# A change to a kernel

A Trainium2 kernel in raw Bass. Each change is traced through the code before it is run; then its result is given, and at the end why.

## The inputs

From the reference program:

~~~python
kernel_name = 'mk_adaln_d2_jaxref_r8_0a7223'
~~~

The reference program's inputs, by name, type and shape:

~~~text
L0_attn_x: float32 [4, 512, 256]
L0_attn_Wq: float32 [256, 256]
L0_attn_Wkv: float32 [32, 256]
L0_attn_Wo: float32 [256, 256]
L0_ffn_router_weight: float32 [64, 256]
L0_ffn_router_bias: float32 [64]
L0_ffn_expert_bias: float32 [64, 256]
L0_c: float32 [4, 256]
L0_wmod: float32 [256, 1536]
L1_attn_Wq: float32 [2048, 256]
L1_attn_Wk: float32 [2048, 256]
L1_attn_Wv: float32 [2048, 256]
L1_attn_Wo: float32 [256, 2048]
L1_attn_gq: float32 [128]
L1_attn_gk: float32 [128]
L1_ffn_lut: float32 [16]
L1_ffn_gate_idx: int32 [688, 256]
L1_ffn_up_idx: int32 [688, 256]
L1_ffn_down_idx: int32 [256, 688]
L1_c: float32 [4, 256]
L1_wmod: float32 [256, 1536]
~~~

## The kernel

This version passes the check below. Parts that the changes do not touch are left out, as marked.

~~~python
from contextlib import ExitStack
import concourse.bass as bass
from concourse import mybir
F32 = mybir.dt.float32
F32R = mybir.dt.float32r
BF16 = mybir.dt.bfloat16
I32 = mybir.dt.int32
ALU = mybir.AluOpType
ACT = mybir.ActivationFunctionType
AX = mybir.AxisListType
P = 128
NB = 4
SEQ = 512
QT = SEQ // P
D = 256
KT = D // P
NH = 16
HD0 = 16
HD1 = 128
HG = 4
NG = NH // HG
ITEMS = HG * QT
ITEMS0 = NH * QT
NE = 64
TOPK = 8
INTER = 688
MT = -(-INTER // P)
LAST = INTER - (MT - 1) * P
LUT = 16
NMOD = 6
SA, CA, GA, SB, CB, GB = range(NMOD)
LATER_MODS = ((0, 1), (0, 2), (1, 0), (1, 1), (1, 2))
NEWTON = 3
NORM_PARTS = 11 + NEWTON
EPS = 1e-5
NEG = -1e30
Q_SLOT = (0, 0, 0, 1, 1, 2)
K_SLOT = (0, 1, 2, 0, 1, 0)
SLOTS = len(Q_SLOT)
SHIFT = SLOTS * HD0
TURN = 23
VALUE = TURN + 2
AFTER = VALUE + 2
VW = 32
LAG1 = 3
SCORE_BANKS = (3, 4, 2)
ORDER = (0, 3, 1, 2)
class Chain:
    def __init__(self, eng, sem):
        self.eng, self.sem, self.base, self.n = eng, sem, 0, 0
    def begin(self, base):
        self.base, self.n = base, 0
    def mark(self, ins):
        self.n += 1
        ins.then_inc(self.sem, 1)
    def wait(self):
        self.eng.wait_ge(self.sem, self.base + self.n)
    def step(self, ins):
        self.mark(ins)
        self.wait()
def rsqrt_seed(dve, ch, y, t, v):
    ch.step(dve.tensor_scalar(t.bitcast(I32), v.bitcast(I32), 1, None, ALU.arith_shift_right))
    ch.mark(dve.tensor_scalar(y.bitcast(I32), t.bitcast(I32), -1.0, float(0x5F3759DF), ALU.mult, ALU.add))
def rsqrt_newton(dve, ch, y, t, v):
    ch.wait()
    ch.step(dve.tensor_tensor(t, y, y, ALU.mult))
    ch.step(dve.scalar_tensor_tensor(out=t, in0=t, scalar=-0.5, in1=v, op0=ALU.mult, op1=ALU.mult))
    ch.mark(dve.scalar_tensor_tensor(out=y, in0=t, scalar=1.5, in1=y, op0=ALU.add, op1=ALU.mult))
def at_step(n, lag, b, new, old):
    if n >= lag:
        return (n - lag, b) if new else (None, None)
    return (n - lag + ITEMS0, b - 1) if old else (None, None)
def f32(ap):
    return ap.bitcast(F32)
def build(nc, a, out):
    x_v = a["x"].rearrange("b (t p) d -> p (b t) d", p=P)
    out_v = out.rearrange("b (t p) d -> p (b t) d", p=P)
    q_parts = nc.dram_tensor("q_parts", (3, D, NB * SEQ), BF16).ap()
    h1_saved = nc.dram_tensor("h1_saved", (NB, P, 2 * KT * SEQ), F32).ap()
    wffn_saved = nc.dram_tensor("wffn_saved", (P, 2 * KT * INTER + MT * D), F32).ap()
    with ExitStack() as top:
        sems = {}
        def sem(name):
            if name not in sems:
                sems[name] = top.enter_context(nc.semaphore(name))
            return sems[name]
        def sb(stack, name, shape, dt=F32):
            return stack.enter_context(nc.sbuf_tensor(name, shape, dt))
        bank = [top.enter_context(nc.psum_tensor(f"bank{i}", [P, 512], F32)) for i in range(8)]
        x = sb(top, "x", [P, NB * QT, D])
        mod1 = sb(top, "mod1", [P, NB, NMOD, D])
        identf = sb(top, "identf", [P, P])
        identb = sb(top, "identb", [P, P], BF16)
        maskb = sb(top, "maskb", [P, P], BF16)
        maskT = sb(top, "maskT", [P, P], BF16)
        pad = sb(top, "pad", [P, 96])
        hN = sb(top, "hN", [P, QT, D])
        hH = sb(top, "hH", [P, KT, SEQ], F32R)
        hL = sb(top, "hL", [P, KT, SEQ], F32R)
        gqk = sb(top, "gqk", [P, 3])
        stats = sb(top, "stats", [P, QT, 6])
        mv = sb(top, "mv", [P, QT, 2])
        sm = sb(top, "sm", [P, 4, 2 * ITEMS])
        negmax = sb(top, "negmax", [P, ITEMS0])
        sums = sb(top, "sums", [P, ITEMS0])
        rsum = sb(top, "rsum", [P, ITEMS0])
        probs = sb(top, "probs", [P, 4, SEQ])
        ytmp = sb(top, "ytmp", [P, 2, D])
        s0 = ExitStack()
        wmod = sb(s0, "wmod", [P, 2, KT, NMOD * D])
        qhi = sb(s0, "qhi", [P, 2, SEQ], BF16)
        qmi = sb(s0, "qmi", [P, 2, SEQ], BF16)
        qlo = sb(s0, "qlo", [P, 2, SEQ], BF16)
        cB = sb(s0, "cB", [P, 2, KT, 1, P])
        qst = sb(s0, "qst", [P, NH * SEQ], BF16)
        mod = [sb(s0, "mod0", [P, NB, NMOD, D]), mod1]
        cT = sb(s0, "cT", [P, 2, KT, NB])
        sc = sb(s0, "sc", [P, 2, KT, NB])
        ones = sb(s0, "ones", [P, P])
        cB0 = sb(s0, "cB0", [P, KT, NB, P])
        W0N = D + P + HD0 + D + NE
        w0 = sb(s0, "w0", [P, KT, W0N])
        w0H = sb(s0, "w0H", [P, KT, W0N], F32R)
        w0L = sb(s0, "w0L", [P, KT, W0N], F32R)
        WQ, WK, WV, WO, WR = (slice(o, o + n) for o, n in
                              ((0, D), (D, P), (D + P, HD0), (D + P + HD0, D), (2 * D + P + HD0, NE)))
        ebias = sb(s0, "ebias", [NE, D])
# ... lines 128 to 130 left out
        nmr = sb(s0, "nmr", [P, HG, QT])
        q32 = probs[:, 0:KT, :]
        sgn = hN[:, 0:2, :]
        kst = sb(s0, "kst", [P, NB * SEQ], BF16)
# ... lines 135 to 181 left out
        def xb(b, t, n=1):
            return x[:, bass.ds(b * QT + t, n), :]
        def modb(l, b, c):
            return mod[l][:, bass.ds(b, 1), c, :]
        def mm3(pe, o, wH, wL, mH, mL, start, stop):
            pe.matmul(o, wL, mH, start=start, stop=False)
            pe.matmul(o, wH, mL, start=False, stop=False)
            return pe.matmul(o, wH, mH, start=False, stop=stop)
        class Norm:
            def __init__(self, name, layer, c, s):
                self.layer, self.c, self.s = layer, c, s
                self.h, self.tp, self.hi, self.lo = (sem(f"{name}_{w}") for w in ("h", "tp", "hi", "lo"))
            def dve(self, dve, ch, b, r):
                for part in range(NORM_PARTS):
                    self.dve_part(part, dve, ch, b, r)
            def dve_part(self, part, dve, ch, b, r, high=hH, low=hL):
# ... lines 198 to 217 left out
                elif part < 6 + NEWTON:
                    ch.wait()
                    for i in range(QT)[half(part - 4 - NEWTON)]:
                        last = dve.tensor_scalar(hN[:, i, :], xb(b, i), mv[:, i, 0:1], sm[:, 2, i:i + 1],
                                                 ALU.subtract, ALU.mult)
                    ch.mark(last)
                elif part < 8 + NEWTON:
                    ch.wait()
                    h = hN[:, half(part - 6 - NEWTON), :]
                    ch.mark(dve.tensor_tensor(h, h, m.to_broadcast([P, QT // 2, D]), ALU.mult))
                elif part < 10 + NEWTON:
                    ch.wait()
# ... lines 230 to 237 left out
            def act(self, act, r, free, high=hH):
                free()
                for k in range(KT):
                    act.wait_ge(self.tp, r * KT + k + 1)
                    act.activation(high[:, k, :], bank[6 + k][:, :], ACT.Copy).then_inc(self.hi, 1)
            def pe(self, pe, r):
                pe.wait_ge(self.h, (r + 1) * 2)
                for k in range(KT):
                    for t in range(QT):
                        last = pe.transpose(bank[6 + k][:, t * P:(t + 1) * P], hN[:, t, k * P:(k + 1) * P],
                                            identf[:, :])
                    last.then_inc(self.tp, 1)
            def wait_ready(self, pe, r):
                pe.wait_ge(self.lo, (r + 1) * KT)
# ... lines 252 to 278 left out
        tr_pe, tr_act = sem("qkT_pe"), sem("qkT_ready")
        s1_pe, max1, exp1, nrm1, t1_pe, ev1, pv1, o1_hi, o1_lo, y1_pe, x1_add = map(
            sem, ("scores1", "max1", "exp1", "normed1", "turned1", "pT1_ready", "pv1", "o1_hi", "o1_lo",
                  "y1_pe", "x1_added"))
        rsum0, y2_gated = sem("rsum0"), sem("y2_gated")
        y1_gated, rsum1 = sem("y1_gated"), sem("rsum1")
        f_loaded, f_zero, f_hi, f_lo = map(sem, ("f_loaded", "f_zero", "f_hi", "f_lo"))
        gu_pe, f_silu, f_h, f_hhi, f_hlo, y2_pe, x2_add, stored = map(
            sem, ("gateup_pe", "silu", "f_h", "f_h_hi", "f_h_lo", "y2_pe", "x2_added", "stored"))
        carriers = [0]
        def vector_carrier(dve):
            dve.memset(pad[:, carriers[0]:carriers[0] + 1], 0.0)
            carriers[0] += 1
        def tensor_carrier(pe, o):
            pe.matmul(o, identb[:, :], identb[:, :], start=True, stop=True)
# ... lines 294 to 317 left out
            def load_q(b, g):
                for s, part in enumerate(Q_SLOT):
                    sp.dma_start(qst[s * HD0:(s + 1) * HD0, g * HG * SEQ:(g + 1) * HG * SEQ].rearrange("d (h t) -> d h t", h=HG),
                                 q_parts[part].rearrange("(h d) t -> d h t", d=HD0)[:, g * HG:(g + 1) * HG, bass.ds(b * SEQ, SEQ)]
                                 ).then_inc(q_loaded[g], 16)
# ... lines 323 to 328 left out
            def load_w1(g):
                sp.dma_start(wg[:, :, :], a["wqkv"][g].rearrange("p (k n) -> p k n", k=3 * KT)).then_inc(w1_loaded, 16)
                sp.dma_start(wo[:, :, :], a["wo1"][g].rearrange("(h p) n -> p h n", p=P)).then_inc(w1_loaded, 16)
            def load_h1(b):
                sp.dma_start(f32(hH[:, :, :]).rearrange("p k t -> p (k t)"), h1_saved[b, :, 0:KT * SEQ]).then_inc(h1_loaded, 16)
                sp.dma_start(f32(hL[:, :, :]).rearrange("p k t -> p (k t)"), h1_saved[b, :, KT * SEQ:]).then_inc(h1_loaded, 16)
# ... lines 335 to 340 left out
            def load_later_h1(g):
                with sp.Fori(1, NB) as b:
                    sp.wait_ge(p1_pe, (g * NB + b) * 3 * QT)
                    load_h1(b)
# ... lines 345 to 357 left out
        def _(pool):
# ... lines 359 to 373 left out
            def link(ins):
                n[0] += 1
                ins.then_inc(gat, 1)
                pool.wait_ge(gat, n[0])
# ... lines 378 to 384 left out
            for i, (src, rows, o, cols, at) in enumerate(jobs):
# ... lines 386 to 395 left out
                for j in range(LUT):
                    link(pool.tensor_scalar(tmp if j else acc, part, float(j), lut[0:rows, j:j + 1],
                                            ALU.is_equal, ALU.mult))
                    if j:
                        link(pool.tensor_tensor(acc, acc, tmp, ALU.add))
# ... lines 401 to 423 left out
        def _(act):
            act.wait_ge(loaded_c, 16)
            act.activation(sc[:, :, :, :], cT[:, :, :, :], ACT.Silu).then_inc(silu_c, 1)
            def copy_mod(u, o, l, b, c):
                act.wait_ge(mod_pe, u + 1)
                for j in range(2):
                    last = act.activation(mod[l][:, b, 2 * c + j, :], o[:, j * D:(j + 1) * D], ACT.Copy,
                                          bias=1.0 if 2 * c + j in (CA, CB) else 0.0)
                last.then_inc(mod_done, 1)
# ... lines 433 to 487 left out
            def split_w1(g):
                act.wait_ge(w1_loaded, (g + 1) * 32)
                act.wait_ge(p1_pe, g * NB * 3 * QT)
                for c in range(3 * KT):
                    act.activation(wgH[:, c, :], wg[:, c, :], ACT.Copy).then_inc(w1_hi, 1)
                act.wait_ge(y1_pe, g * NB * 2)
                for c in range(HG):
                    act.activation(woH[:, c, :], wo[:, c, :], ACT.Copy).then_inc(w1_hi, 1)
            def steps0(b, scores=False, values=False, after=False, end=False):
                for n in range(ITEMS0):
                    for t in range(QT):
                        i, batch = at_step(n, 4 + t, b, scores, values)
                        if i is not None and i % ITEMS == ITEMS - 1:
                            g = i // ITEMS
                            act.wait_ge(nm_pe, batch * NG + g + 1)
                            to = qst[SHIFT:P, g * HG * SEQ:(g + 1) * HG * SEQ].rearrange("p (h t q) -> p h t q", h=HG, t=QT)
                            act.activation(to[:, :, t, :], bank[4][SHIFT:P, :].rearrange("p (h q) -> p h q", h=HG),
                                           ACT.Copy, scale=kmask[SHIFT:P, 4 + t:5 + t]).then_inc(nm_ready, 1)
                    i, batch = at_step(n, TURN, b, scores, values)
                    if i is not None:
                        w = SEQ - i % QT * P
                        act.wait_ge(st_pe, batch * ITEMS0 + i + 1)
                        act.wait_ge(pv0, batch * ITEMS0 + max(i - 3, 0))
                        act.activation(probs[:, i % 4, 0:w], bank[2 + i % 2][:, 0:w], ACT.Exp).then_inc(exp0, 1)
                    i, batch = at_step(n, VALUE, b, scores, values)
                    if i == 0:
                        act.wait_ge(pv0, batch * ITEMS0)
                        act.activation(vS[:, :, 0:HD0], v0[:, bass.ds(batch * QT, QT), :], ACT.Copy).then_inc(v_moved, 1)
                    i, batch = at_step(n, VALUE + 1, b, scores, values)
                    if i is not None and i % ITEMS == ITEMS - 1:
                        act.wait_ge(pv0, batch * ITEMS0 + i + 1)
                        act.wait_ge(o_turned, batch * NG + i // ITEMS)
                        act.activation(oRaw[:, :], bank[5][:, :], ACT.Copy).then_inc(o_copied, 1)
                    i, batch = at_step(n, AFTER, b - 1, after, end)
                    if i is not None:
                        after0(i, batch, isinstance(batch, int) and batch == NB - 1)
# ... lines 524 to 534 left out
            def rounds1(g):
                with act.Fori(0, NB) as b:
# ... lines 537 to 543 left out
                    for u in range(2 * QT):
# ... lines 545 to 547 left out
                        act.activation(dst, bank[u % 3][:, :].rearrange("p (h t) -> p h t", h=HG), ACT.Copy,
                                       scale=1.0 if u % 2 else gqk[:, 2:3]).then_inc(tr_act, 1)
                    for s in range(ITEMS + LAG1 + 2):
                        if s < ITEMS:
                            i = s
                            n = (ORDER[i % QT] + 1) * P
                            act.wait_ge(max1, it * ITEMS + i + 1)
                            act.wait_ge(t1_pe, it * ITEMS + max(i - 3, 0))
                            act.activation(probs[:, i % 4, 0:n], bank[SCORE_BANKS[i % 3]][:, 0:n], ACT.Exp,
                                           bias=negmax[:, i:i + 1], accum_out=sums[:, i:i + 1]).then_inc(exp1, 1)
                        i = s - LAG1
                        if 0 <= i < ITEMS:
                            h, t = i // QT, ORDER[i % QT]
                            act.wait_ge(t1_pe, it * ITEMS + i + 1)
                            act.wait_ge(pv1, it * HG + max(h - 1, 0))
                            at = t * (t + 1) // 2 * P
                            act.activation(pT1[:, h % 2, at:at + (t + 1) * P], bank[5 + i % 2][:, 0:(t + 1) * P],
                                           ACT.Copy).then_inc(ev1, 1)
                        i = s - LAG1 - 2
                        if i >= 0 and i % QT == QT - 1:
                            h = i // QT
# ... lines 569 to 575 left out
            def swiglu(b, following):
                for m in range(MT):
                    act.wait_ge(gu_pe, b * MT + m + 1)
                    act.wait_ge(f_h, b * MT + max(m - 1, 0))
                    act.activation(sg[:, m % 2, :], bank[2 * (m % 2)][:, :], ACT.Silu).then_inc(f_silu, 1)
                    act.wait_ge(f_h, b * MT + m + 1)
                    act.wait_ge(y2_pe, b * 2)
                    act.activation(hmH[:, m, :], hf[:, m % 2, :], ACT.Copy).then_inc(f_hhi, 1)
                if following is not None:
                    norm_f1.act(act, following, lambda: act.wait_ge(gu_pe, following * MT))
# ... lines 586 to 591 left out
        def _(dve):
# ... lines 593 to 595 left out
            for k in range(KT):
                for b in range(NB):
                    last = dve.tensor_scalar(cB0[:, k, b, :], ones[:, :], sc[:, 0, k, b:b + 1], None, ALU.mult)
            last.then_inc(cb_ready, 1)
            norm_ch, ch = chains[1], chains[0]
            def norm_parts(b):
                norm_ch.begin(b * NORM_STEPS)
                for part in range(NORM_PARTS - 1):
                    norm_a0.dve_part(part, dve, norm_ch, b, b)
                assert norm_ch.n == NORM_STEPS, norm_ch.n
            def qkv0(b, following):
# ... lines 607 to 620 left out
                dve.wait_ge(k_hi, b + 1)
                kb, lo = bank[2][:, :], probs[:, 2, :]
                hb, mb = qst[:, 0:SEQ], qst[:, SEQ:2 * SEQ]
                ch.step(dve.tensor_tensor(lo, kb, hb, ALU.subtract))
                ch.step(dve.tensor_copy(mb, lo))
                ch.step(dve.tensor_tensor(lo, lo, mb, ALU.subtract))
                ch.step(dve.tensor_scalar(lo, lo, kmask[:, 2:3], kmask[:, 3:4], ALU.mult, ALU.add))
                ch.step(dve.scalar_tensor_tensor(out=lo, in0=mb, scalar=kmask[:, 1:2], in1=lo, op0=ALU.mult, op1=ALU.add))
                dve.scalar_tensor_tensor(out=kst[:, bass.ds(b * SEQ, SEQ)], in0=hb, scalar=kmask[:, 0:1], in1=lo,
                                         op0=ALU.mult, op1=ALU.add).then_inc(k_read, 1)
                assert ch.n == QK0_STEPS, ch.n
            dve.wait_ge(loaded_x0, 16)
# ... lines 633 to 643 left out
            def after0(n, b, last):
# ... lines 645 to 648 left out
                if n in (0, 2):
# ... lines 650 to 652 left out
                    sign, mag = (w.rearrange("p (one c) d -> p one c d", one=1) for w in (sgn, ytmp[:, :, :]))
                    ch.step(dve.tensor_scalar(sign, g, 0.0, 2.0, ALU.is_ge, ALU.mult))
                    ch.step(dve.scalar_tensor_tensor(out=mag, in0=g, scalar=-1.0, in1=g, op0=ALU.mult, op1=ALU.max))
                    ch.step(dve.tensor_scalar(sign, sign, -1.0, None, ALU.add))
                    ch.step(dve.scalar_tensor_tensor(out=g, in0=mag, scalar=0.25, in1=sign, op0=ALU.max, op1=ALU.mult))
                elif n in (4, 5):
                    k = n - 4
                    dve.wait_ge(ot_hi, b * KT + k + 1)
                    dve.tensor_tensor(oL0[:, k, :], bank[6 + k][:, :], f32(oH0[:, k, :]), ALU.subtract).then_inc(ot_lo, 1)
                elif n in (9, 10):
                    t2 = n - 9
                    dve.wait_ge(y0_pe, b * 2 + t2 + 1)
                    ch.step(dve.tensor_tensor(ytmp[:, :, :], bank[6 + t2][:, :].rearrange("p (t d) -> p t d", d=D),
                                              modb(0, b, GA).to_broadcast([P, 2, D]), ALU.mult))
                    ch.step(dve.tensor_tensor(xb(b, 2 * t2, 2), xb(b, 2 * t2, 2), ytmp[:, :, :], ALU.add))
                elif 11 <= n < 10 + NORM_PARTS:
# ... lines 669 to 690 left out
                elif n == 35:
                    ch.step(dve.tensor_reduce(rsm[:, 3, :], ex[:, :, :], AX.X, ALU.add))
                    ch.step(dve.tensor_tensor(rsm[:, 3, :], rsm[:, 3, :], rsm[:, 2, :], ALU.mult))
                    dve.tensor_tensor(ex[:, :, :], ex[:, :, :], rsm[:, 2, :].rearrange("p (t one) -> p t one", one=1).to_broadcast([P, QT, NE]),
                                      ALU.mult).then_inc(r_w, 1)
                elif n == 41:
                    dve.wait_ge(r_y, b + 1)
                    for t in range(QT):
                        y = bank[6 + t // 2][:, (t % 2) * D:(t % 2 + 1) * D]
                        last = dve.scalar_tensor_tensor(out=hN[:, t, :], in0=hN[:, t, :], scalar=rsm[:, 3, t:t + 1], in1=y,
                                                        op0=ALU.mult, op1=ALU.add)
                    ch.step(last)
                elif n in (42, 43):
                    h = hN[:, 2 * (n - 42):2 * (n - 42) + 2, :]
                    ch.mark(dve.tensor_tensor(h, h, modb(0, b, GB).to_broadcast([P, 2, D]), ALU.mult))
                elif n in (44, 45):
                    ch.wait()
# ... lines 708 to 716 left out
            def split_w1(g, which):
                for c in range(3 * KT + HG)[which]:
                    dve.wait_ge(w1_hi, g * (3 * KT + HG) + c + 1)
                    whole, hi, lo = (w[:, c, :] for w in (wg, wgH, wgL)) if c < 3 * KT else (
                        w[:, c - 3 * KT, :] for w in (wo, woH, woL))
                    dve.tensor_tensor(lo, whole, f32(hi), ALU.subtract).then_inc(w1_lo, 1)
            def steps0(b, scores=False, values=False, after=False, end=False):
                for n in range(ITEMS0):
                    if scores:
                        w = (n % QT + 1) * P
                        dve.wait_ge(s0_pe, b * ITEMS0 + n + 1)
                        dve.tensor_reduce(negmax[:, n:n + 1], bank[n % 2][:, 0:w], AX.X, ALU.max,
                                          negate=True).then_inc(max0, 1)
                    i, batch = at_step(n, 1, b, scores, values)
                    if i is not None and i % ITEMS == ITEMS - 1:
                        g = i // ITEMS
                        nm = negmax[:, g * ITEMS:(g + 1) * ITEMS].rearrange("p (h t) -> p h t", t=QT)
                        hi, mi, lo = (nmp[:, :, SHIFT + j * QT:SHIFT + (j + 1) * QT] for j in range(3))
                        nm_ch.begin((batch * NG + g) * 3)
                        dve.wait_ge(max0, batch * ITEMS0 + i + 1)
                        dve.wait_ge(nm_pe, batch * NG + g)
                        nm_ch.step(dve.tensor_copy(hi, nm))
                        nm_ch.mark(dve.tensor_tensor(nmr[:, :, :], nm, hi, ALU.subtract))
                    i, batch = at_step(n, 2, b, scores, values)
                    if i is not None and i % ITEMS == ITEMS - 1:
                        nm_ch.wait()
                        nm_ch.step(dve.tensor_copy(mi, nmr[:, :, :]))
                        dve.tensor_tensor(lo, nmr[:, :, :], mi, ALU.subtract).then_inc(nm_split, 1)
                    i, batch = at_step(n, VALUE + 2, b, scores, values)
                    if i is not None and i % ITEMS == ITEMS - 1:
                        g = i // ITEMS
                        dve.wait_ge(o_turned, batch * NG + g + 1)
                        pv = bank[4][:, :].rearrange("p (t h d) -> p t h d", t=QT, d=VW)
                        dve.reciprocal(rsum0_t[:, :, :, :], pv[:, :, :, HD0:HD0 + 1]).then_inc(rsum0, 1)
                        dve.wait_ge(rsum0, batch * NG + g + 1)
                        if g == 0:
                            dve.wait_ge(ot_pe, batch * KT)
                        dve.tensor_tensor(
                            oTok[:, :, g * HG * HD0:(g + 1) * HG * HD0].rearrange("p t (h d) -> p t h d", d=HD0),
                            pv[:, :, :, 0:HD0], rsum0_t[:, :, :, :].to_broadcast([P, QT, HG, HD0]),
                            ALU.mult).then_inc(oev0, 1)
                    i, batch = at_step(n, AFTER, b - 1, after, end)
                    if i is not None:
                        if i == ITEMS0 - AFTER:
                            resume.setdefault(i, ch.n)
                            ch.begin(batch * NB0_STEPS)
                            ch.n = resume[i]
                        after0(i, batch, isinstance(batch, int) and batch == NB - 1)
            resume, nm_ch = {}, chains[4]
            steps0(0, scores=True)
            steps0(1, scores=True, values=True, after=True)
            with dve.Fori(2, NB) as b:
                steps0(b, scores=True, values=True, after=True, end=True)
            steps0(NB, values=True, after=True, end=True)
            steps0(NB + 1, end=True)
            ch = chains[3]
            def add_y1(it, b):
                for t2 in range(2):
                    dve.wait_ge(y1_pe, it * 2 + t2 + 1)
                    dve.tensor_tensor(ytmp[:, :, :], bank[5 + t2][:, :].rearrange("p (t d) -> p t d", d=D),
                                      modb(1, b, GA).to_broadcast([P, 2, D]), ALU.mult).then_inc(y1_gated, 1)
                    dve.wait_ge(y1_gated, it * 2 + t2 + 1)
                    dve.tensor_tensor(xb(b, 2 * t2, 2), xb(b, 2 * t2, 2), ytmp[:, :, :], ALU.add).then_inc(x1_add, 1)
                    dve.wait_ge(x1_add, it * 2 + t2 + 1)
            def round1(it, before):
                ch.begin(it * N1_STEPS)
                for u in range(2 * QT):
                    dve.wait_ge(p1_act, it * 3 * QT + u + 1)
                    vector_carrier(dve)
                    for h in range(HG):
                        last = dve.bn_stats(qkst[:, u * HG + h, :], qk[:, u // 2, u % 2, h * HD1:(h + 1) * HD1])
                    last.then_inc(p1_dve, 1)
                dve.wait_ge(p1_dve, (it + 1) * 2 * QT)
                v, w = sm[:, 0, :], sm[:, 2, :]
                me, mo = qkst[:, :, 1], qkst[:, :, 4]
                ch.step(dve.tensor_tensor(v, me, me, ALU.mult))
                ch.step(dve.tensor_tensor(w, mo, mo, ALU.mult))
                ch.step(dve.tensor_tensor(v, v, w, ALU.add))
                ch.step(dve.tensor_tensor(w, qkst[:, :, 2], qkst[:, :, 5], ALU.add))
                ch.step(dve.scalar_tensor_tensor(out=v, in0=w, scalar=2.0 / HD1, in1=v, op0=ALU.mult, op1=ALU.add))
                ch.step(dve.tensor_scalar(v, v, 0.5, EPS, ALU.mult, ALU.add))
                rsqrt_seed(dve, ch, w, sm[:, 1, :], v)
                for _ in range(NEWTON):
                    rsqrt_newton(dve, ch, w, sm[:, 1, :], v)
                ch.wait()
                for u in range(2 * QT):
                    rows = qk[:, u // 2, u % 2, :].rearrange("p (h d) -> p h d", d=HD1)
                    r = sm[:, 2, u * HG:(u + 1) * HG].rearrange("p (h one) -> p h one", one=1)
                    dve.tensor_tensor(rows, rows, r.to_broadcast([P, HG, HD1]), ALU.mult).then_inc(qk_norm, 1)
                if before is not None:
                    add_y1(it - 1, before)
                for s in range(ITEMS + LAG1 + 3):
                    if s < ITEMS:
                        i, n = s, (ORDER[s % QT] + 1) * P
                        dve.wait_ge(s1_pe, it * ITEMS + i + 1)
                        dve.tensor_reduce(negmax[:, i:i + 1], bank[SCORE_BANKS[i % 3]][:, 0:n], AX.X, ALU.max,
                                          negate=True).then_inc(max1, 1)
                    i = s - 1
                    if 0 <= i < ITEMS:
                        dve.wait_ge(exp1, it * ITEMS + i + 1)
                        dve.reciprocal(rsum[:, i:i + 1], sums[:, i:i + 1]).then_inc(rsum1, 1)
                    i = s - 2
                    if 0 <= i < ITEMS:
                        n = (ORDER[i % QT] + 1) * P
                        dve.wait_ge(rsum1, it * ITEMS + i + 1)
                        dve.tensor_scalar(probs[:, i % 4, 0:n], probs[:, i % 4, 0:n], rsum[:, i:i + 1], None,
                                          ALU.mult).then_inc(nrm1, 1)
                    i = s - LAG1 - 3
                    if i >= 0 and i % QT == QT - 1:
                        h = i // QT
                        dve.wait_ge(o1_hi, it * HG + h + 1)
                        dve.tensor_tensor(oL1[:, h, :], bank[7][:, :], f32(oH1[:, h, :]),
                                          ALU.subtract).then_inc(o1_lo, 1)
                assert ch.n == N1_STEPS, ch.n
            def rounds1(g):
                round1(g * NB, None)
                with dve.Fori(1, NB) as b:
                    round1(g * NB + b, b - 1)
            with dve.Fori(0, NG - 1) as g:
                rounds1(g)
                split_w1(g + 1, slice(0, 3 * KT))
                add_y1(g * NB + NB - 1, NB - 1)
                split_w1(g + 1, slice(3 * KT, 3 * KT + HG))
            rounds1(NG - 1)
            add_y1(NG * NB - 1, NB - 1)
            ch = chains[5]
            def swiglu(b, following):
                for m in range(MT):
                    dve.wait_ge(f_silu, b * MT + m + 1)
                    dve.wait_ge(f_hlo, b * MT + max(m - 1, 0))
                    dve.tensor_tensor(hf[:, m % 2, :], bank[2 * (m % 2) + 1][:, :], sg[:, m % 2, :], ALU.mult).then_inc(f_h, 1)
                    if following is not None:
                        if m == 0:
                            ch.begin(following * NORM_STEPS)
                        for part in range(NORM_PARTS - 1)[m * 3:(m + 1) * 3]:
                            norm_f1.dve_part(part, dve, ch, following, following)
                    dve.wait_ge(f_hhi, b * MT + m + 1)
                    dve.tensor_tensor(hmL[:, m, :], hf[:, m % 2, :], f32(hmH[:, m, :]), ALU.subtract).then_inc(f_hlo, 1)
                if following is not None:
                    norm_f1.dve_part(NORM_PARTS - 1, dve, ch, following, following)
                for t2 in range(2):
                    dve.wait_ge(y2_pe, b * 2 + t2 + 1)
                    dve.tensor_tensor(ytmp[:, :, :], bank[4 + t2][:, :].rearrange("p (t d) -> p t d", d=D),
                                      modb(1, b, GB).to_broadcast([P, 2, D]), ALU.mult).then_inc(y2_gated, 1)
                    dve.wait_ge(y2_gated, b * 2 + t2 + 1)
                    dve.tensor_tensor(xb(b, 2 * t2, 2), xb(b, 2 * t2, 2), ytmp[:, :, :], ALU.add).then_inc(x2_add, 1)
                    dve.wait_ge(x2_add, b * 2 + t2 + 1)
            ch.begin(0)
            norm_f1.dve(dve, ch, 0, 0)
            assert ch.n == NORM_STEPS, ch.n
            with dve.Fori(0, NB - 1) as b:
                swiglu(b, b + 1)
            swiglu(NB - 1, None)
        @block.tensor
        def _(pe):
            def modulation(o, c_rows, l, c):
                for k in range(KT):
                    last = pe.matmul(o, c_rows[k], wmod[:, l, k, c * 2 * D:(c + 1) * 2 * D],
                                     start=(k == 0), stop=(k == KT - 1))
                last.then_inc(mod_pe, 1)
            pe.wait_ge(cb_ready, 1)
            pe.wait_ge(loaded_m0, 16)
            for b in range(NB):
                if b >= 2:
                    pe.wait_ge(mod_done, b - 1)
                modulation(bank[4 + b % 2][:, :], [cB0[:, k, b, :] for k in range(KT)], 0, 0)
            norm_a0.pe(pe, 0)
            pe.wait_ge(w0_lo, 1)
            pe.wait_ge(loaded_m, 32)
            def qkv0(b, following):
                norm_a0.wait_ready(pe, b)
                for m in range(KT + 1):
                    if m < KT:
                        pe.wait_ge(q_scaled, b * KT)
                    else:
                        pe.wait_ge(k_read, b)
                    cols = slice(m * P, (m + 1) * P)
                    for k in range(KT):
                        last = mm3(pe, bank[m][:, :], w0H[:, k, cols], w0L[:, k, cols], hH[:, k, :], hL[:, k, :],
                                   k == 0, k == KT - 1)
                    last.then_inc(qkv_pe, 1)
                pe.wait_ge(v_read, b)
                for t in range(QT):
                    rows = slice(t * P, (t + 1) * P)
                    for k in range(KT):
                        last = mm3(pe, bank[3][:, t * HD0:(t + 1) * HD0], hH[:, k, rows], hL[:, k, rows],
                                   w0H[:, k, WV], w0L[:, k, WV], k == 0, k == KT - 1)
                last.then_inc(qkv_pe, 1)
# ... lines 905 to 935 left out
                    norm_f0.wait_ready(pe, b)
                    for t in range(QT):
                        rows = slice(t * P, (t + 1) * P)
                        for k in range(KT):
                            last = mm3(pe, bank[6][:, t * NE:(t + 1) * NE], hH[:, k, rows], hL[:, k, rows],
                                       w0H[:, k, WR], w0L[:, k, WR], k == 0, k == KT - 1)
                    last.then_inc(r_pe, 1)
                elif n == 37:
                    pe.wait_ge(r_w, b + 1)
                    tensor_carrier(pe, bank[7][:, 0:P])
                    for t in range(QT):
                        last = pe.transpose(bank[7][0:NE, t * P:(t + 1) * P], ex[:, t, :], identf[:, :])
                    last.then_inc(r_tp, 1)
                elif n == 39:
                    pe.wait_ge(r_wT, b + 1)
                    for t in range(QT):
                        last = pe.matmul(bank[6 + t // 2][:, (t % 2) * D:(t % 2 + 1) * D], wT[:, t * P:(t + 1) * P], ebias[:, :],
                                         start=True, stop=True)
                    last.then_inc(r_y, 1)
                elif n == 59:
                    norm_a1.pe(pe, b)
            def steps0(b, scores=False, values=False, after=False, end=False):
                for n in range(ITEMS0):
                    if scores:
                        h, t = n // QT, n % QT
                        w = (t + 1) * P
                        if n % ITEMS == 0:
                            pe.wait_ge(q_loaded[n // ITEMS], (b + 1) * SLOTS * 16)
                        pe.wait_ge(max0, b * ITEMS0 + max(n - 1, 0))
                        pe.matmul(bank[n % 2][:, 0:w], qst[0:SHIFT, h * SEQ + t * P:h * SEQ + w],
                                  kst[0:SHIFT, bass.ds(b * SEQ, w)], start=True, stop=False)
                        pe.matmul(bank[n % 2][:, t * P:w], identb[:, :], maskb[:, :], start=False,
                                  stop=True).then_inc(s0_pe, 1)
                    i, batch = at_step(n, 3, b, scores, values)
                    if i is not None and i % ITEMS == ITEMS - 1:
                        g = i // ITEMS
                        pe.wait_ge(nm_split, batch * NG + g + 1)
                        if not isinstance(batch, int) or batch * NG + g > 0:
                            pe.wait_ge(oev0, batch * NG + g - 1)
                        for h in range(HG):
                            last = pe.matmul(bank[4][:, h * P:(h + 1) * P], nmp[:, h, :], identb[:, :], start=True, stop=True)
                        last.then_inc(nm_pe, 1)
                    i, batch = at_step(n, TURN, b, scores, values)
                    if i is not None:
                        h, k = i // QT, i % QT
                        w = SEQ - k * P
                        if i % ITEMS == 0:
                            pe.wait_ge(nm_ready, (batch * NG + i // ITEMS + 1) * QT)
                        pe.wait_ge(exp0, batch * ITEMS0 + max(i - 1, 0))
                        pe.matmul(bank[2 + i % 2][:, 0:w], kst[:, bass.ds(batch * SEQ + k * P, P)],
                                  qst[:, h * SEQ + k * P:(h + 1) * SEQ], start=True, stop=False)
                        pe.matmul(bank[2 + i % 2][:, 0:P], identb[:, :], maskT[:, :], start=False,
                                  stop=True).then_inc(st_pe, 1)
                    i, batch = at_step(n, VALUE, b, scores, values)
                    if i is not None:
                        h, k = i // QT, i % QT
                        rows = slice(h % HG * VW, (h % HG + 1) * VW)
                        if i == 0:
                            pe.wait_ge(v_moved, batch + 1)
                        if i % ITEMS == 0:
                            pe.wait_ge(o_copied, batch * NG + i // ITEMS)
                        pe.wait_ge(exp0, batch * ITEMS0 + i + 1)
                        pe.matmul(bank[5][rows, k * P:], vS[:, k, :], probs[:, i % 4, 0:SEQ - k * P],
                                  start=(k == 0), stop=(k == QT - 1)).then_inc(pv0, 1)
                    i, batch = at_step(n, VALUE + 2, b, scores, values)
                    if i is not None and i % ITEMS == ITEMS - 1:
                        pe.wait_ge(o_copied, batch * NG + i // ITEMS + 1)
                        for t in range(QT):
                            last = pe.transpose(bank[4][:, t * P:(t + 1) * P], oRaw[:, t * P:(t + 1) * P], identf[:, :])
                        last.then_inc(o_turned, 1)
                    i, batch = at_step(n, AFTER, b - 1, after, end)
                    if i is not None:
                        after0(i, batch)
            steps0(0, scores=True)
            steps0(1, scores=True, values=True, after=True)
            with pe.Fori(2, NB) as b:
                steps0(b, scores=True, values=True, after=True, end=True)
            steps0(NB, values=True, after=True, end=True)
            steps0(NB + 1, end=True)
            def out_proj1(it):
                pe.wait_ge(o1_lo, (it + 1) * HG)
                for t in range(QT):
                    rows = slice(t * P, (t + 1) * P)
                    for h in range(HG):
                        last = mm3(pe, bank[5 + t // 2][:, (t % 2) * D:(t % 2 + 1) * D], oH1[:, h, rows], oL1[:, h, rows],
                                   woH[:, h, :], woL[:, h, :], h == 0, h == HG - 1)
                    if t % 2:
                        last.then_inc(y1_pe, 1)
            def round1(g, it, first):
                pe.wait_ge(w1_lo, g * (3 * KT + HG) + (3 * KT if first else 3 * KT + HG))
                pe.wait_ge(h1_loaded, (it + 1) * 32)
                pe.wait_ge(exp1, it * ITEMS)
                for u in range(3 * QT):
                    t, c = (u // 2, u % 2) if u < 2 * QT else (u - 2 * QT, 2)
                    if u >= 3:
                        pe.wait_ge(p1_act, it * 3 * QT + u - 2)
                    else:
                        pe.wait_ge(tr_act, it * 2 * QT)
                    rows = slice(t * P, (t + 1) * P)
                    for k in range(KT):
                        w = c * KT + k
                        last = mm3(pe, bank[u % 3][:, :], hH[:, k, rows], hL[:, k, rows], wgH[:, w, :], wgL[:, w, :],
                                   k == 0, k == KT - 1)
                    last.then_inc(p1_pe, 1)
                if not first:
                    out_proj1(it - 1)
                pe.wait_ge(p1_act, (it + 1) * 3 * QT)
                for u in range(2 * QT):
                    pe.wait_ge(qk_norm, it * 2 * QT + u + 1)
                    if u >= 3:
                        pe.wait_ge(tr_act, it * 2 * QT + u - 2)
                    for h in range(HG):
                        last = pe.transpose(bank[u % 3][:, h * P:(h + 1) * P],
                                            qk[:, u // 2, u % 2, h * HD1:(h + 1) * HD1], identf[:, :])
                    last.then_inc(tr_pe, 1)
                for s in range(ITEMS + LAG1 + 1):
                    if s < ITEMS:
                        i, h, t = s, s // QT, ORDER[s % QT]
                        n = (t + 1) * P
                        if i < QT:
                            pe.wait_ge(tr_act, it * 2 * QT + 2 * (t + 1))
                        pe.wait_ge(exp1, it * ITEMS + max(i - 2, 0))
                        pe.matmul(bank[SCORE_BANKS[i % 3]][:, 0:n], qT[:, h, t * P:n], kT[:, h, 0:n], start=True, stop=False)
                        pe.matmul(bank[SCORE_BANKS[i % 3]][:, t * P:n], identb[:, :], maskb[:, :], start=False,
                                  stop=True).then_inc(s1_pe, 1)
                    i = s - LAG1
                    if 0 <= i < ITEMS:
                        t = ORDER[i % QT]
                        if i == 0:
                            pe.wait_ge(x1_add, it * 2)
                        pe.wait_ge(nrm1, it * ITEMS + i + 1)
                        pe.wait_ge(ev1, it * ITEMS + max(i - 1, 0))
                        for k in range(t + 1):
                            last = pe.transpose(bank[5 + i % 2][:, k * P:(k + 1) * P],
                                                probs[:, i % 4, k * P:(k + 1) * P], identf[:, :])
                        last.then_inc(t1_pe, 1)
                    i = s - LAG1 - 1
                    if 0 <= i and i % QT == QT - 1:
                        h = i // QT
                        pe.wait_ge(ev1, it * ITEMS + i + 1)
                        pe.wait_ge(o1_lo, it * HG + h)
                        for t in range(QT):
                            for k in range(t + 1):
                                at = (t * (t + 1) // 2 + k) * P
                                last = pe.matmul(bank[7][:, t * P:(t + 1) * P], v1[:, k, h * HD1:(h + 1) * HD1],
                                                 pT1[:, h % 2, at:at + P], start=(k == 0), stop=(k == t))
                        last.then_inc(pv1, 1)
            with pe.Fori(0, NG) as g:
                round1(g, g * NB, True)
                with pe.Fori(1, NB) as b:
                    round1(g, g * NB + b, False)
                out_proj1(g * NB + NB - 1)
            def swiglu(b, following):
                norm_f1.wait_ready(pe, b)
                for m in range(MT):
                    pe.wait_ge(f_h, b * MT + max(m - 1, 0))
                    for w in range(2):
                        for k in range(KT):
                            last = mm3(pe, bank[2 * (m % 2) + w][:, :], wguH[:, w, k, m * P:(m + 1) * P],
                                       wguL[:, w, k, m * P:(m + 1) * P], hH[:, k, :], hL[:, k, :], k == 0, k == KT - 1)
                    last.then_inc(gu_pe, 1)
                if following is not None:
                    norm_f1.pe(pe, following)
                pe.wait_ge(f_hlo, (b + 1) * MT)
                pe.wait_ge(x2_add, b * 2)
                for t in range(QT):
                    rows = slice(t * P, (t + 1) * P)
                    for m in range(MT):
                        last = mm3(pe, bank[4 + t // 2][:, (t % 2) * D:(t % 2 + 1) * D], hmH[:, m, rows], hmL[:, m, rows],
                                   wdH[:, m, :], wdL[:, m, :], m == 0, m == MT - 1)
                    if t % 2:
                        last.then_inc(y2_pe, 1)
            pe.wait_ge(f_zero, 2)
            pe.wait_ge(f_lo, 2 * KT + 2)
            norm_f1.pe(pe, 0)
            with pe.Fori(0, NB - 1) as b:
                swiglu(b, b + 1)
            swiglu(NB - 1, None)
RSQRT_STEPS = 2 + 3 * NEWTON
NORM_STEPS = 2 + 2 + RSQRT_STEPS + 2 + 2
QK0_STEPS = KT + 5
NB0_STEPS = 2 * 4 + 4 + NORM_STEPS + 1 + 2 + 4 + 1 + 4 + NORM_STEPS
N1_STEPS = 5 + 1 + RSQRT_STEPS
def kernel(**inputs):
    import numpy as np
    import concourse.bacc as bacc
    from concourse.bass_utils import run_bass_kernel_spmd
    i = {k: np.asarray(v) for k, v in inputs.items()}
    kmask = np.zeros((P, 4 + QT), np.float32)
    kmask[SHIFT:, 3] = 1
    for part in range(3):
        for t in range(QT):
            kmask[SHIFT + part * QT + t, 4 + t] = 1
    for s, part in enumerate(K_SLOT):
        kmask[s * HD0:(s + 1) * HD0, part] = 1
    wk, wv = i["L0_attn_Wkv"][:HD0], i["L0_attn_Wkv"][HD0:]
    wqkv = np.stack([i[f"L1_attn_W{c}"].T for c in "qkv"]).reshape(3, KT, P, NG, HG * HD1)
    arrays = {
        "x": i["L0_attn_x"],
        "cT": np.stack([i[f"L{l}_c"].T for l in range(2)]).reshape(2, KT, P, NB).transpose(2, 0, 1, 3),
        "wmod0": i["L0_wmod"],
        "wmod1": i["L1_wmod"],
        "wq0": i["L0_attn_Wq"].T,
        "wk0": np.tile(wk.T, (1, P // HD0)),
        "wv0": wv.T,
        "wo0": i["L0_attn_Wo"].T,
        "wr": i["L0_ffn_router_weight"].T,
        "ebias": i["L0_ffn_expert_bias"],
        "rbias": i["L0_ffn_router_bias"].reshape(1, NE),
        "kmask": kmask,
        "wqkv": wqkv.transpose(3, 2, 0, 1, 4).reshape(NG, P, 3 * KT * HG * HD1),
        "wo1": i["L1_attn_Wo"].T.reshape(NG, HG * HD1, D),
        "gqk": np.stack([i["L1_attn_gq"], i["L1_attn_gk"]], axis=1),
        "lut": i["L1_ffn_lut"].reshape(1, LUT),
        "idx_gate": i["L1_ffn_gate_idx"].T,
        "idx_up": i["L1_ffn_up_idx"].T,
        "idx_down": i["L1_ffn_down_idx"].T,
    }
    arrays = {k: np.ascontiguousarray(v) for k, v in arrays.items()}
    nc = bacc.Bacc("TRN2", target_bir_lowering=False, num_devices=1)
    aps = {k: nc.dram_tensor(f"in_{k}", v.shape, mybir.dt.from_np(v.dtype), kind="ExternalInput").ap()
           for k, v in arrays.items()}
    out = nc.dram_tensor("out", (NB, SEQ, D), F32, kind="ExternalOutput").ap()
    build(nc, aps, out)
    r = run_bass_kernel_spmd(nc, [{f"in_{k}": v for k, v in arrays.items()}], core_ids=[0])
    return r.results[0]["out"]
~~~

## The check

Each version is built for the chip and then run in the instruction-level simulator with its race detector on. The run must end, and the outputs must be finite and agree with the reference within bounds. A version can fail by a data race, a semaphore race, a deadlock, NaN or inf, wrong values, a read of memory that it has not written, or a refusal by the build. The simulator fills memory that was never written with NaN and refuses most reads of bytes that still belong to an earlier tile.

## Change 1, to the kernel above

~~~diff
--- before.py
+++ after.py
@@ -38,13 +38,13 @@
 K_SLOT = (0, 1, 2, 0, 1, 0)
 SLOTS = len(Q_SLOT)
 SHIFT = SLOTS * HD0
-TURN = 23
+TURN = 29
 VALUE = TURN + 2
 AFTER = VALUE + 2
 VW = 32
 LAG1 = 3
 SCORE_BANKS = (3, 4, 2)
-ORDER = (0, 3, 1, 2)
+ORDER = (0, 2, 1, 3)
 class Chain:
     def __init__(self, eng, sem):
         self.eng, self.sem, self.base, self.n = eng, sem, 0, 0
@@ -805,7 +805,13 @@
                     dve.tensor_tensor(rows, rows, r.to_broadcast([P, HG, HD1]), ALU.mult).then_inc(qk_norm, 1)
                 if before is not None:
                     add_y1(it - 1, before)
-                for s in range(ITEMS + LAG1 + 3):
+                for s in range(ITEMS + LAG1 + 4):
+                    i = s - 2
+                    if 0 <= i < ITEMS:
+                        n = (ORDER[i % QT] + 1) * P
+                        dve.wait_ge(rsum1, it * ITEMS + i + 1)
+                        dve.tensor_scalar(probs[:, i % 4, 0:n], probs[:, i % 4, 0:n], rsum[:, i:i + 1], None,
+                                          ALU.mult).then_inc(nrm1, 1)
                     if s < ITEMS:
                         i, n = s, (ORDER[s % QT] + 1) * P
                         dve.wait_ge(s1_pe, it * ITEMS + i + 1)
@@ -815,13 +821,7 @@
                     if 0 <= i < ITEMS:
                         dve.wait_ge(exp1, it * ITEMS + i + 1)
                         dve.reciprocal(rsum[:, i:i + 1], sums[:, i:i + 1]).then_inc(rsum1, 1)
-                    i = s - 2
-                    if 0 <= i < ITEMS:
-                        n = (ORDER[i % QT] + 1) * P
-                        dve.wait_ge(rsum1, it * ITEMS + i + 1)
-                        dve.tensor_scalar(probs[:, i % 4, 0:n], probs[:, i % 4, 0:n], rsum[:, i:i + 1], None,
-                                          ALU.mult).then_inc(nrm1, 1)
-                    i = s - LAG1 - 3
+                    i = s - LAG1 - 4
                     if i >= 0 and i % QT == QT - 1:
                         h = i // QT
                         dve.wait_ge(o1_hi, it * HG + h + 1)
@@ -1013,10 +1013,11 @@
             steps0(NB, values=True, after=True, end=True)
             steps0(NB + 1, end=True)
             def out_proj1(it):
-                pe.wait_ge(o1_lo, (it + 1) * HG)
                 for t in range(QT):
                     rows = slice(t * P, (t + 1) * P)
                     for h in range(HG):
+                        if t == 0:
+                            pe.wait_ge(o1_lo, it * HG + h + 1)
                         last = mm3(pe, bank[5 + t // 2][:, (t % 2) * D:(t % 2 + 1) * D], oH1[:, h, rows], oL1[:, h, rows],
                                    woH[:, h, :], woL[:, h, :], h == 0, h == HG - 1)
                     if t % 2:
@@ -1096,11 +1097,12 @@
                     last.then_inc(gu_pe, 1)
                 if following is not None:
                     norm_f1.pe(pe, following)
-                pe.wait_ge(f_hlo, (b + 1) * MT)
                 pe.wait_ge(x2_add, b * 2)
                 for t in range(QT):
                     rows = slice(t * P, (t + 1) * P)
                     for m in range(MT):
+                        if t == 0:
+                            pe.wait_ge(f_hlo, b * MT + m + 1)
                         last = mm3(pe, bank[4 + t // 2][:, (t % 2) * D:(t % 2 + 1) * D], hmH[:, m, rows], hmL[:, m, rows],
                                    wdH[:, m, :], wdL[:, m, :], m == 0, m == MT - 1)
                     if t % 2:
~~~

### Trace

1. Hunks in order.
- `TURN` 23→29, so `VALUE` = 31 and `AFTER` = 33. This touches `steps0` on three engines, banks 2 to 5, `qst`, `oRaw`, `vS`, and the resume point of `after0`.
- `ORDER` (0,3,1,2)→(0,2,1,3). This touches `tr_act`, banks 3/4/2, `probs` and `pT1`.
- DVE `round1`: the `nrm1` block moves ahead of the max block, and the range grows from 22 to 23 steps.
- The `o1_lo` lag goes from s-6 to s-7.
- `out_proj1`: one `o1_lo` wait becomes four inside t == 0.
- `swiglu` on PE: one `f_hlo` wait becomes six inside t == 0.

2. Index coverage under `TURN` = 29. `at_step(n, 29, ...)` gives items 0..34 for n = 29..63, then 35..63 for n = 0..28 of the next call. `VALUE` gives 0..32, then 33..63. `AFTER` gives 0..30, then 31..63 for n = 0..32. `steps0(NB, values=True, after=True, end=True)` has the old halves of TURN and VALUE, and `steps0(NB + 1, end=True)` finishes `after0` 31..63 of batch 3. No item is lost or repeated.

3. Resume point on DVE: `if i == ITEMS0 - AFTER` is now i == 31, which is n = 0 of a call with `end=True`. The first such call is the `Fori` body, after `steps0(1)` traced items 0..30, so `resume.setdefault(31, ch.n)` stores the count after item 30. `ch.begin(batch * NB0_STEPS)` and `ch.n = resume[i]` then restore it for each batch. The split falls in the router part, whose lines are left out. The count itself carries across whichever step it is.

4. Are the nm rows of `qst` ready when TURN reads them? For group 0, the split ends at n = 17, the PE nm matmuls run at n = 18, ACT copies at n = 19..22, and TURN starts at n = 29. `pe.wait_ge(nm_ready, (batch * NG + i // ITEMS + 1) * QT)` still stands. Rewriting the rows for batch b, group 3 happens at the next call's n = 3..6, and the previous batch's transposed scores of that group ended at n = 28 of call b. ACT's wait on `nm_pe` follows them in PE order, and the Trainium skill says matmuls complete in program order.

5. Bank 4 is shared by nm(g) at step 18+16g and the output transposes of group g' at 48+16g'. Does `oev0 >= batch * NG + g - 1` still cover the last reader?
- The latest transposes before nm(g) are group g-2, at step 16+16g. The count g-1 is exactly groups 0..g-2. At g = 2 they run at 48, nm runs at 50, and the wait is 1. The margin shrank from 8 steps to 2, but the count still matches.
- In the other direction, transposes of g-1 at 32+16g follow TURN item 16g at 29+16g, which waited for all four `nm_ready` copies. ACT has left the bank.

6. Could that coincidence deadlock?
- DVE step 16+16g does max, then the nm copies (waiting for `nm_pe` g, from PE step 2+16g), then waits for `o_turned` from PE step 16+16g.
- That PE step needs `max0` only up to DVE step 14+16g, plus `o_copied` from ACT step 15+16g, which needs `pv0` from PE step 14+16g.
- PE step 18 needs DVE steps 16 and 17. Every edge points to an earlier or equal step, so there is no cycle.

7. Other lags. `VALUE - TURN` and `AFTER - VALUE` are both still 2, so the `probs` slot waits (`pv0` at i-3, `exp0` at i+1), `vS` (`pv0` at batch*64) and `oRaw` are unchanged relative to one another. Group 3 is turned at n = 32 and `after0` item 0 is at n = 33. For `load_q`, group 2 of `qst` is last read at n = 12 and needed at n = 32, and group 3 at n = 28 and n = 48. Room exists, though the wait before `load_q` is left out, as are ACT's h1 stores.

8. `ORDER`. Score items 0..3 have t = 0,2,1,3 and wait `tr_act` for 2, 6, 4, 8. kT blocks 0..t need u up to 2t+1, and 2(t+1) covers that. Formerly item 1 waited for 8, so is bank 2 at item 2 still free? The qk transposes use `bank[u % 3]`, so bank 2 holds u = 2 and u = 5. Item 1's wait for 6 means u = 5 has been copied out, and PE keeps that order for item 2. Items 0 and 1 use banks 3 and 4, while ACT may still be reading banks 0 and 1 for u = 6, 7. From item 4 on, item 3's wait for 8 has passed.

9. `probs` and `pT1` with the new order. Exp, max, normalisation and the transposes all take n or t from the same `ORDER[i % QT]`. `pT1` is addressed by t(t+1)/2, independent of order, and PV runs after `ev1` reaches item 4h+3. All ten blocks of a head are present.

10. Moved normalisation. At step s, DVE now does norm(s-2), max(s), recip(s-1).
- `rsum1` for item s-2 was issued at step s-1 and has a wait. That reciprocal waited for `exp1` of item s-2, so `probs` is also written.
- First trip: s = 2 normalises item 0, with rsum from s = 1. Middle: s = 10 normalises 8. Last: s = 17 normalises 15, `rsum1` = 16.
- PE transposes of item s-3 need DVE step s-1. ACT's exp(s-1) needs max(s-1) and transposes up to s-5, from PE step s-2. No circular wait appears.

11. `o1_lo` at i = s-7: s = 10, 14, 18, 22 gives i = 3, 7, 11, 15, and range(23) includes 22. PE's PV for head h sits at s = 7, 11, 15, 19 and waits `o1_lo` h. Head 1 at PE s = 11 needs DVE s = 10, which needs ACT's `o1_hi` at s = 8, after PV of head 0 at PE s = 7. DVE step 10 also needs score item 10 and exp item 9, both reachable before PE's stop in step 11. Bank 7 is still read before its overwrite. `ch.n` gains no step, so the assert on `N1_STEPS` holds.

12. `out_proj1`. The first matmul now waits only for `o1_lo` = 4it+1. Did the full wait also guard banks 5 and 6? PV of head 3 earlier on PE waited `ev1 >= it * ITEMS + 16`, so ACT has read both banks. y1 of the prior round was covered by `x1_add` before the transposes. At t = 0, head h reads `oH1[h]` and `oL1[h]`, both written before increment h+1, and t = 1..3 follow all four waits. `woH` and `woL` were covered by the non-first rounds' full `w1_lo` wait. Overwriting oL1 next round needs a later `pv1`, which follows these matmuls.

13. `swiglu`. For b = 0, t = 0 waits 1..6; for b = 3 it waits 19..24. Each `f_hlo` follows `f_hhi` for the same m, so `hmH` and `hmL` of that chunk exist. Banks 4 and 5 are separate from gate/up banks 0..3 and norm banks 6 and 7, and `x2_add >= b * 2` stays. At b = 0, `norm_f1.wait_ready` already put DVE beyond its last y1 read. ACT's hmH rewrite waits `y2_pe >= b * 2`. The open accumulation group pauses at waits with no other PE write between.

14. Weighing. No printed line breaks. The riskiest accesses are nm(g) into bank 4 two steps after the output transposes, closed by the `oev0` wait at g-1, and score item 2 in bank 2, closed by item 1's `tr_act` wait of 6. Residual doubt lies in the left-out SP and `after0` lines. The forecast is a pass.

Verdict before the run: it passes the check (chance of passing: 87 in 100).

### Result

The version passed the check.

## Why change 1 passed

A near version deadlocked:

~~~text
DeadlockException: Deadlock detected!
simulate(): machine quiescent with 31 timeline(s) still parked — deadlock:
  core 0 I-1130: parked on SemWait { wait: SyncWait { sync_type: semaphore, id: 157, ant_name: Some("pv0"), wait_mode: sem_ge_imm, wait_value: Some(64), wait_reg: None }, receive_overhead_ns: 8 }
  core 0 I-3106: parked on SemWait { wait: SyncWait { sync_type: semaphore, id: 150, ant_name: Some("scores0"), wait_mode: sem_ge_imm, wait_value: Some(91), wait_reg: None }, receive_overhead_ns: 7 }
[cut]
~~~

From that version to this one (the hunks that bear on the fault; 4 others are left out):

~~~diff
--- before.py
+++ after.py
@@ -39,11 +39,11 @@
 SLOTS = len(Q_SLOT)
 SHIFT = SLOTS * HD0
-TURN = 23
-VALUE = TURN + 3
+TURN = 29
+VALUE = TURN + 2
 AFTER = VALUE + 2
 VW = 32
 LAG1 = 3
 SCORE_BANKS = (3, 4, 2)
-ORDER = (0, 3, 1, 2)
+ORDER = (0, 2, 1, 3)
 class Chain:
     def __init__(self, eng, sem):
~~~

The easiest break is the batch boundary in `steps0`. ACT's first exponential of a batch runs at n = `TURN` and waits on `pv0` for `batch * ITEMS0 + max(i - 3, 0)`, so every value matmul of the previous batch must be issued.

PE issues value item 63 at n = `VALUE` - 1. PE's TURN item 2, at n = `TURN` + 2, first waits `exp0` for `batch * ITEMS0 + max(i - 1, 0)` = one exponential of the new batch, and the TURN block precedes the VALUE block in a step. So `VALUE` - 1 must be below `TURN` + 2. `VALUE = TURN + 2` keeps it: item 63 goes at n = 30, and the `exp0` wait comes at n = 31.

The near version had `TURN = 23`, `VALUE = TURN + 3`. In call 1, item 63 fell at n = 25, behind the wait for `exp0` 65. ACT, at n = 23, waited for `pv0` 64. That is the printed `pv0` 64, likely this ACT wait. PE had issued 64 + 26 = 90 scores, so DVE's n = 26 wait for `scores0` 91 never ended, which matches the message. The rule comes from the code; the message confirms the values. The value of `TURN` cancels out: 29 is as safe here as 23. With `TURN = 29`, a gap of 3 is not run.

On a chip. No chip run of this version is shown, and a pass in the simulator leaves that open.

The trace in hindsight. The forecast was right. Step 7 decided this risk: "`VALUE - TURN` and `AFTER - VALUE` are both still 2" keeps the `pv0` and `exp0` order of the passing kernel. It did not work out why 2 is needed. Step 6's cycle check covers only its listed edges and misses a forward one: ACT at n = 29 needs PE's value item 63 at n = 30. The run settles, for the simulator, the doubts about bank 4 (step 5), bank 2 (step 8) and the split waits (steps 12 and 13). Step 3's resume split and step 7's `load_q` timing and h1 stores rested on left-out lines.

To carry over. When the lags of a software pipeline change, check the first items of a new batch: a wait clamped by `max(i - 3, 0)` demands the whole previous batch. The last producer of that batch must be issued before its engine waits on work of the new batch that this clamped wait holds back.
